# A change to a kernel

A Trainium2 kernel in Tile for eight cores. Each change is traced through the code before it is run; then its result is given, and at the end why.

## The reference

~~~python
import numpy as np
import jax
import jax.numpy as jnp
def _softmax(x, axis=-1):
    return jax.nn.softmax(x, axis=axis)
def _gelu(x):
    return jax.nn.gelu(x, approximate=True)
def _silu(x):
    return jax.nn.silu(x)
def _sigmoid(x):
    return jax.nn.sigmoid(x)
def _layernorm(x, axis=-1, eps=1e-05):
    m = jnp.mean(x, axis=axis, keepdims=True)
    v = jnp.var(x, axis=axis, keepdims=True)
    return (x - m) / jnp.sqrt(v + eps)
def _scatter_add(tgt, idx, src, axis=0):
    return tgt.at[idx].add(src)
def _segment_sum(src, seg, n):
    return jax.ops.segment_sum(src, seg, n)
kernel_name = 'mk_recurrent_d1_jaxref_r8_1aa4d4'
def setup_float32(seed: int=0):
    np.random.seed(seed)
    _w = jnp.asarray
    def _L0_attn_setup():
        import jax, jax.numpy as jnp
        import numpy as np
        DIM = 128
        DIM_HEADS = 128
        HEADS = 8
        DHEAD = DIM_HEADS // HEADS
        EPS = 1e-06
        def _l2norm(t, axis=-1):
            n = jnp.sqrt(jnp.sum(t * t, axis=axis, keepdims=True))
            return t / jnp.maximum(n, 1e-12)
        key = jax.random.key(0)
        k1, k2, k3 = jax.random.split(key, 3)
        x = jax.random.normal(k1, (8, 512, DIM), dtype=jnp.float32)
        norm_weight = jnp.ones((DIM,), dtype=jnp.float32)
        w_qkv = jax.random.normal(k2, (3 * DIM_HEADS, DIM), dtype=jnp.float32) * (1.0 / np.sqrt(DIM))
        temperature = jnp.zeros((HEADS, 1, 1), dtype=jnp.float32)
        w_out = jax.random.normal(k3, (DIM, DIM_HEADS), dtype=jnp.float32) * (1.0 / np.sqrt(DIM_HEADS))
        return {'x': x, 'norm_weight': norm_weight, 'w_qkv': w_qkv, 'temperature': temperature, 'w_out': w_out}
    _L0_attn_in = _L0_attn_setup()
    def _L0_ffn_setup():
        import jax, jax.numpy as jnp
        import numpy as np
        B, S, D, E, F = (2, 256, 128, 8, 512)
        key = jax.random.key(0)
        ks = jax.random.split(key, 4)
        return {'hidden_states': jax.random.normal(ks[0], (B, S, D), dtype=jnp.float32), 'Wr': jax.random.normal(ks[1], (D, E), dtype=jnp.float32) * (1.0 / np.sqrt(D)), 'W1': jax.random.normal(ks[2], (E, D, F), dtype=jnp.float32) * (1.0 / np.sqrt(D)), 'b1': jnp.zeros((E, F), dtype=jnp.float32), 'W2': jax.random.normal(ks[3], (E, F, D), dtype=jnp.float32) * (1.0 / np.sqrt(F)), 'b2': jnp.zeros((E, D), dtype=jnp.float32)}
    _L0_ffn_in = _L0_ffn_setup()
    _d = {'L0_attn_x': _L0_attn_in['x'], 'L0_attn_norm_weight': _L0_attn_in['norm_weight'], 'L0_attn_w_qkv': _L0_attn_in['w_qkv'], 'L0_attn_temperature': _L0_attn_in['temperature'], 'L0_attn_w_out': _L0_attn_in['w_out'], 'L0_ffn_Wr': _L0_ffn_in['Wr'], 'L0_ffn_W1': _L0_ffn_in['W1'], 'L0_ffn_b1': _L0_ffn_in['b1'], 'L0_ffn_W2': _L0_ffn_in['W2'], 'L0_ffn_b2': _L0_ffn_in['b2']}
    _x0 = _d['L0_attn_x']
    _d['L0_attn_x'] = jax.random.normal(jax.random.fold_in(jax.random.key(0), 1), (2, 1024, 128), dtype=_x0.dtype)
    del _x0
    return _d
def reference_float32(L0_attn_x, L0_attn_norm_weight, L0_attn_w_qkv, L0_attn_temperature, L0_attn_w_out, L0_ffn_Wr, L0_ffn_W1, L0_ffn_b1, L0_ffn_W2, L0_ffn_b2):
    def _L0_attn_ref(x, norm_weight, w_qkv, temperature, w_out):
        import jax, jax.numpy as jnp
        import numpy as np
        DIM = 128
        DIM_HEADS = 128
        HEADS = 8
        DHEAD = DIM_HEADS // HEADS
        EPS = 1e-06
        def _l2norm(t, axis=-1):
            n = jnp.sqrt(jnp.sum(t * t, axis=axis, keepdims=True))
            return t / jnp.maximum(n, 1e-12)
        b, n, _ = x.shape
        ms = jnp.mean(x * x, axis=-1, keepdims=True)
        xn = x * jax.lax.rsqrt(ms + EPS) * norm_weight
        qkv = jnp.einsum('bnc,oc->bno', xn, w_qkv)
        qkv = qkv.reshape(b, n, 3, HEADS, DHEAD).transpose(2, 0, 3, 4, 1)
        q, k, v = (qkv[0], qkv[1], qkv[2])
        q = _l2norm(q)
        k = _l2norm(k)
        q = q * jnp.exp(temperature)
        sim = jnp.einsum('bhin,bhjn->bhij', q, k)
        attn = jax.nn.softmax(sim, axis=-1)
        out = jnp.einsum('bhij,bhjn->bhin', attn, v)
        out = out.transpose(0, 3, 1, 2).reshape(b, n, HEADS * DHEAD)
        return jnp.einsum('bnc,oc->bno', out, w_out)
    def _L0_ffn_ref(hidden_states, Wr, W1, b1, W2, b2):
        import jax, jax.numpy as jnp
        import numpy as np
        B, S, D, E, F = (2, 256, 128, 8, 512)
        b, s, d = hidden_states.shape
        e = Wr.shape[1]
        x = hidden_states.reshape(b * s, d)
        router_logits = x @ Wr
        router_probs = jax.nn.softmax(router_logits, axis=-1)
        expert_idx = jnp.argmax(router_probs, axis=-1)
        p_max = jnp.max(router_probs, axis=-1, keepdims=True)
        def expert_mlp(w1, bb1, w2, bb2):
            h = jax.nn.gelu(x @ w1 + bb1, approximate=False)
            return h @ w2 + bb2
        outs = jax.vmap(expert_mlp)(W1, b1, W2, b2)
        onehot = jax.nn.one_hot(expert_idx, e, dtype=x.dtype)
        next_states = jnp.einsum('te,etd->td', onehot, outs)
        out = p_max * next_states
        return out.reshape(b, s, d)
    x = L0_attn_x
    xn = _layernorm(x, axis=-1)
    s = _L0_attn_ref(xn, L0_attn_norm_weight, L0_attn_w_qkv, L0_attn_temperature, L0_attn_w_out)
    g = _silu(_L0_ffn_ref(xn, L0_ffn_Wr, L0_ffn_W1, L0_ffn_b1, L0_ffn_W2, L0_ffn_b2))
    x = x + s * g
    return x
_drawn_inputs = setup_float32
def setup_float32(seed=0):
    import zlib
    import numpy as np
    out = dict(_drawn_inputs(seed))
    spreads = {'L0_attn_norm_weight': (1.0, 0.6),
     'L0_attn_temperature': (0.0, 2.0),
     'L0_ffn_b1': (0.0, 0.8),
     'L0_ffn_b2': (0.0, 0.8)}
    factors = {}
    for name, (base, spread) in spreads.items():
        noise = np.random.default_rng([zlib.crc32(name.encode()), seed]).standard_normal(out[name].shape)
        drawn = base * np.exp(spread * noise) if base else spread * noise
        out[name] = jnp.asarray(drawn.astype(out[name].dtype))
    for name, factor in factors.items():
        out[name] = (out[name] * factor).astype(out[name].dtype)
    return out
def setup_inputs():
    return {k: jnp.asarray(v).astype(jnp.bfloat16) for k, v in setup_float32(0).items()}
def reference(**inputs):
    out = reference_float32(**{k: v.astype(jnp.float32) for k, v in inputs.items()})
    return jax.tree.map(lambda v: v.astype(jnp.bfloat16), out)
~~~

## The kernel

This version passes the check below.

~~~python
from contextlib import ExitStack
from concourse import bass, mybir
from concourse.libnrt import get_dma_mask_from_physical, logical_to_physical_core_id, PhysicalAddress
F32 = mybir.dt.float32
F16 = mybir.dt.float16
BF = mybir.dt.bfloat16
I32 = mybir.dt.int32
ACT = mybir.ActivationFunctionType
ALU = mybir.AluOpType
AX = mybir.AxisListType
ENG = mybir.EngineType
NE, FF, D, C = 8, 512, 128, 64
NS = NE * C
def input_shard_spec():
    return {"L0_attn_x": ("core_a", ("core_b", "hbm"), None)}
def kernel(tc, ins, outs):
    nc = tc.nc
    x, out = ins["L0_attn_x"], outs[0]
    wr, w1, w2 = ins["L0_ffn_Wr"], ins["L0_ffn_W1"], ins["L0_ffn_W2"]
    b1, b2 = ins["L0_ffn_b1"], ins["L0_ffn_b2"]
    wqkv, wout = ins["L0_attn_w_qkv"], ins["L0_attn_w_out"]
    nw, temp = ins["L0_attn_norm_weight"], ins["L0_attn_temperature"]
    V, S, G, T = nc.vector, nc.scalar, nc.gpsimd, nc.tensor
    with (
        tc.sbuf_pool(name="wk", bufs=1) as wk,
        tc.psum_pool(name="ps", bufs=8) as psp,
        tc.manual_schedule(engines={ENG.PE, ENG.Activation, ENG.DVE, ENG.Pool, ENG.SP}),
    ):
        def mm(o, l, r, **k):
            k.setdefault("start", True)
            k.setdefault("stop", True)
            T.matmul(o, lhsT=l, rhs=r, **k)
        def psum(shape, dt, name):
            return psp.tile(shape, dt, name=name, tag="ps")
        def sb(shape, dt, name):
            return wk.tile(shape, dt, name=name)
        x_sb = sb([128, 2, D], BF, "x_sb")
        wr_sb = sb([128, NE], BF, "wr_sb")
        wq_sb = sb([128, 3, D], BF, "wq_sb")
        wo_sb = sb([64, 2, D], BF, "wo_sb")
        b1w = sb([16, FF], BF, "b1w")
        b2r = sb([NE, D], BF, "b2r")
        nw_sb = sb([128, 1], BF, "nw_sb")
        tp_sb = sb([128, 1], BF, "tp_sb")
        w1_sb = [sb([128, 2, FF], BF, f"w1_{k}") for k in range(4)]
        w2_sb = [sb([128, 2, 4, D], BF, f"w2_{k}") for k in range(4)]
        nc.sync.dma_start(out=x_sb[:], in_=x.rearrange("o (p j) d -> p (o j) d", j=2))
        nc.sync.dma_start(out=wq_sb[:], in_=wqkv.rearrange("(p t) c -> p t c", t=3))
        b1v = b1[:, :]
        nc.sync.dma_start(out=b1w[:, 0:FF - 1], in_=bass.AP(tensor=b1v.tensor, offset=b1v.offset,
                                                           ap=[[1, 2], [FF, NE], [1, FF - 1]]))
        for k in range(4):
            nc.sync.dma_start(out=w1_sb[k][:], in_=w1[2 * k:2 * k + 2].rearrange("e d f -> d e f"))
            if k == 1:
                tv = temp[:, :, 0]
                nc.sync.dma_start(out=tp_sb[:], in_=bass.AP(tensor=tv.tensor, offset=tv.offset, ap=[[1, 8], [0, 16], [1, 1]]))
        nc.sync.dma_start(out=wo_sb[:], in_=wout.rearrange("(p t) c -> p t c", t=2))
        nc.sync.dma_start(out=b2r[:], in_=b2[:, :])
        for k in range(2):
            nc.sync.dma_start(out=w2_sb[k][:], in_=w2[2 * k:2 * k + 2].rearrange("e (p c) d -> p e c d", c=4))
        NP = 33
        gall = sb([128, 8, NP], F32, "gall")
        every = sb([128, 8, 2 * D], BF, "every")
        ident = sb([128, 128], BF, "ident")
        ones = sb([128, 128], BF, "ones")
        nones = sb([128, 128], BF, "nones")
        cm = sb([128, 128], BF, "cm")
        tri = sb([128, 128], BF, "tri")
        eps = sb([128, 2], F32, "eps")
        ee = sb([128, 1], F32, "ee")
        ev = sb([128, 17], F32, "ev")
        ncap = sb([1, 1], F32, "ncap")
        G.dma_start(out=wr_sb[:], in_=wr[:, :])
        V.memset(eps[:, 0:1], 1e-5)
        V.memset(eps[:, 1:2], 1e-11)
        V.memset(ident[:], 1.0)
        V.memset(tri[:], -1.0)
        V.memset(cm[:], 1.0 / 128.0)
        V.memset(ones[:], 1.0)
        V.memset(nones[:], -1.0)
        V.memset(ee[:], 2.718281828459045)
        V.memset(ev[:], -0.5)
        V.memset(ncap[:], -float(C))
        V.memset(every[:, 1:8, :], 0.0)
        pid = V.partition_id()
        bsel = V.snap(pid - pid % 4).with_bounds(min_val=0, max_val=4)
        warm = sb([1, 2], F32, "warm")
        S.activation(warm[:, 0:1], eps[0:1, 0:1], ACT.Sqrt)
        G.affine_select(out=ident[:], in_=ident[:], compare_op=ALU.is_equal, fill=0.0, base=0,
                        pattern=[[-1, 128]], channel_multiplier=1)
        G.dma_start(out=nw_sb[:], in_=nw.rearrange("(p o) -> p o", o=1))
        base = sb([1, 2, NE], BF, "base")
        G.iota(base[:], pattern=[[0, 2], [-256, NE]], base=2048, channel_multiplier=0, allow_small_or_imprecise_dtypes=True)
        G.affine_select(out=tri[:], in_=tri[:], compare_op=ALU.is_ge, fill=0.0, base=-1,
                        pattern=[[1, 128]], channel_multiplier=-1)
        ion = sb([128, NE, C], F16, "ion")
        G.iota(ion[:], pattern=[[-256, NE], [-1, C]], base=2048, channel_multiplier=0, allow_small_or_imprecise_dtypes=True)
        eb = sb([16, 2, 2, 4, C], BF, "eb")
        def fill_eb(eng, h):
            for q in range(2):
                i0 = 8 * q + 4 * h
                eng.tensor_copy(eb[:, h, q], ident[0:16, i0:i0 + 4].rearrange("a (b o) -> a b o", o=1).broadcast_to([16, 4, C]))
        fill_eb(V, 0)
        first_exchange = ExitStack()
        cc = first_exchange.enter_context(tc.collective(replica_groups=[list(range(8))], shared_outs=[gall[:]], sems=1))
        nwf = sb([128, 1], F32, "nwf")
        G.tensor_copy(nwf[:], nw_sb[:])
        fill_eb(G, 1)
        bl8 = sb([128, 8, 16], BF, "bl8")
        G.memset(bl8[:], 1.0)
        G.affine_select(out=bl8[:], in_=bl8[:], compare_op=ALU.is_ge, fill=0.0, base=0,
                        pattern=[[-16, 8], [0, 16]], channel_multiplier=1)
        G.affine_select(out=bl8[:], in_=bl8[:], compare_op=ALU.is_ge, fill=0.0, base=15,
                        pattern=[[16, 8], [0, 16]], channel_multiplier=-1)
        pp = psum([128, 2, NE], F32, "p_p")
        pxT = psum([128, 256], BF, "p_xT")
        pw = psum([128, NE], F32, "p_w")
        mm(pw[:], cm[:], wr_sb[:])
        wrc = sb([128, 2, NE], BF, "wrc")
        wrf = sb([128, NE], F32, "wrf")
        V.tensor_tensor(wrc[:, 0, :], wr_sb[:], pw[:], ALU.subtract)
        V.tensor_tensor(wrf[:], wr_sb[:], pw[:], ALU.subtract)
        V.tensor_tensor(wrc[:, 1, :], wrf[:], wrc[:, 0, :], ALU.subtract)
        mm(pp[:], ones[0:1, :], base[:], stop=False)
        st = sb([128, 2, 6], F32, "st")
        mv = sb([128, 2, 2], F32, "mv")
        for j in range(2):
            T.transpose(pxT[:, j * 128:(j + 1) * 128], x_sb[:, j, :], ident[:])
            V.bn_stats(st[:, j, :], x_sb[:, j, :])
        xT = sb([128, 256], BF, "xT")
        S.copy(xT[:], pxT[:])
        for j in range(2):
            V.bn_aggr(mv[:, j, :], st[:, j, :])
        mean, var = mv[:, :, 0], mv[:, :, 1]
        pl = psum([128, 2, NE], F32, "p_l")
        for j in range(2):
            for i in range(2):
                mm(pl[:, j, :], xT[:, j * 128:(j + 1) * 128], wrc[:, i, :], start=i == 0, stop=i == 1)
        sd = sb([128, 2, 2], F32, "sd")
        S.activation(sd[:, 0, :], var, ACT.Sqrt, bias=eps[:, 0:1])
        S.activation(sd[:, 1, :], var, ACT.Sqrt, bias=eps[:, 1:2], scale=1.0 + 1e-6)
        pwT = psum([128, 3, D], BF, "p_wT")
        for t in range(3):
            T.transpose(pwT[:, t, :], wq_sb[:, t, :], ident[:])
        xc = sb([128, 2, D], BF, "xc")
        for j in range(2):
            V.tensor_scalar(xc[:, j, :], x_sb[:, j, :], mv[:, j, 0:1], None, ALU.subtract)
        pxc = psum([128, 256], BF, "p_xcT")
        for j in range(2):
            T.transpose(pxc[:, j * 128:(j + 1) * 128], xc[:, j, :], ident[:])
        lc = sb([128, 2, NE], F32, "lc")
        S.copy(lc[:], pl[:])
        mx = sb([128, 2, 1], F32, "mx")
        V.reduce_max(mx[:, :, 0], pl[:], axis=AX.X)
        rs = sb([128, 2, 2], F32, "rs")
        V.reciprocal(rs[:], sd[:])
        mask = sb([128, 2, NE], BF, "mask")
        V.tensor_tensor(mask[:], pl[:], mx[:].broadcast_to([128, 2, NE]), ALU.is_equal)
        wT = sb([128, 3 * D], BF, "wT")
        S.mul(wT[:].rearrange("c (p t) -> c t p", t=3), pwT[:], nwf[:])
        xcT = sb([128, 256], BF, "xcT")
        S.copy(xcT[:], pxc[:])
        mm(pp[:], tri[:], mask[:], start=False, stop=False)
        mm(pp[:, 1, :], nones[:], mask[:, 0, :], start=False)
        pct = psum([1, NE], F32, "p_ct")
        for j in range(2):
            mm(pct[:], ones[:, 0:1], mask[:, j, :], start=j == 0, stop=j == 1)
        xn = sb([128, 2, D], BF, "xn")
        for j in range(2):
            V.tensor_scalar(xn[:, j, :], xc[:, j, :], rs[:, 0, j:j + 1], None, ALU.mult)
        cd = sb([128, 2, NE], F32, "cd")
        V.tensor_tensor(cd[:], pp[:], mask[:], ALU.mult)
        code = sb([128, 2], F32, "code")
        V.reduce_max(code[:], cd[:], axis=AX.X)
        def bank(ph, h, cp):
            mm(ph[:], b1w[:, 2 * cp:FF - 1:4], eb[:, h], stop=False)
        phs = {}
        pqk = [psum([128, 2 * D], F32, f"p_qk{j}") for j in range(2)]
        phs[0, 0] = psum([128, 2, 256], F32, "ph00")
        bank(phs[0, 0], 0, 0)
        qk = sb([128, 2, 2, D], BF, "qk")
        for j in range(2):
            mm(pqk[j][:], xcT[:, j * 128:(j + 1) * 128], wT[:, 0:2 * D])
            S.mul(qk[:, j].rearrange("p t c -> p (t c)"), pqk[j][:], rs[:, 1, j:j + 1])
        over = sb([1, NE], F32, "over")
        flag = sb([1, 1], F32, "flag")
        S.activation(over[:], pct[:], ACT.Relu, bias=ncap[:], accum_out=flag[:])
        S.activation(warm[:, 1:2], eps[0:1, 0:1], ACT.Gelu)
        oh = sb([128, 2, NS], BF, "oh")
        ionf = ion[:].rearrange("p e c -> p (e c)")
        for h in range(2):
            s = slice(h * 256, h * 256 + 256)
            for j in range(2):
                V.tensor_scalar(oh[:, j, s], ionf[:, s], code[:, j:j + 1], None, ALU.is_equal)
        ly = sb([128, 2, NE], F32, "ly")
        for j in range(2):
            G.tensor_scalar(ly[:, j, :], lc[:, j, :], mx[:, j, :], rs[:, 0, j:j + 1], ALU.subtract, ALU.mult)
        tpf = sb([128, 1], F32, "tpf")
        G.tensor_copy(tpf[:], tp_sb[:])
        et = sb([128, 1], F32, "et")
        G.tensor_tensor(et[:], ee[:], tpf[:], ALU.pow)
        accd = sb([128, 2, D], BF, "accd")
        G.memset(accd[:], 0.0)
        sq = sb([128, 2, 2, D], BF, "sq")
        for j in range(2):
            V.tensor_mul(sq[:, j], qk[:, j], qk[:, j])
        def gather(ps, o_, h):
            for j in range(2):
                mm(ps[:], xn[:, j, :], o_[:, j, h * 256:(h + 1) * 256], start=j == 0, stop=j == 1)
        psel = [psum([128, 256], F32, f"p_sel{h}") for h in range(2)]
        gather(psel[0], oh, 0)
        pS = psum([128, 32], F32, "p_s")
        pN = psum([128, 33], F32, "p_n")
        for j in range(2):
            for g in range(4):
                s = slice(32 * g, 32 * g + 32)
                mm(pS[s, :], qk[:, j, 0, s], qk[:, j, 1, s], start=j == 0, stop=j == 1)
        for g in range(4):
            s = slice(32 * g, 32 * g + 32)
            for j in range(2):
                mm(pN[s, 0:32], ones[:, 0:32], sq[:, j, 1, s], start=j == 0, stop=j == 1)
        for j in range(2):
            mm(pN[:, 32:33], sq[:, j, 0, :], ones[:, 0:1], start=j == 0, stop=j == 1)
        gather(psel[1], oh, 1)
        phs[0, 1] = psum([128, 2, 256], F32, "ph01")
        bank(phs[0, 1], 0, 1)
        xs = sb([128, NS], BF, "xs")
        V.tensor_copy(xs[:, 0:256], psel[0][:])
        blk2 = sb([128, 2, 16], F32, "blk2")
        V.reduce_sum(blk2[:], bl8[:].rearrange("p (a b) j -> p b j a", b=2), axis=AX.X)
        pay = sb([128, NP], F32, "pay")
        sbk = sb([128, 2, 2, 16], F32, "sbk")
        V.tensor_tensor(sbk[:, 0], pS[:].rearrange("p (b j) -> p b j", b=2), blk2[:], ALU.mult)
        V.tensor_tensor(sbk[:, 1], pN[:, 0:32].rearrange("p (b j) -> p b j", b=2), blk2[:], ALU.mult)
        V.tensor_copy(pay[:, 32:33], pN[:, 32:33])
        V.tensor_tensor(pay[:, 0:32].rearrange("p (s j) -> p s j", s=2), sbk[:, :, 0, :], sbk[:, :, 1, :], ALU.add)
        inc = cc.remote_dma_broadcast_einops(gall[:], pay[:], remote_sem=cc.sems[0], repeat="R p f -> S p R f")
        V.tensor_copy(w2_sb[2][0:1, 0, 0, 0:1], pay[0:1, 0:1])
        nc.sync.dma_start(out=w2_sb[2][:], in_=w2[4:6].rearrange("e (p c) d -> p e c d", c=4))
        for h in range(2):
            nc.sync.dma_start(out=w2_sb[3][:, h], in_=w2[6 + h].rearrange("(p c) d -> p c d", c=4))
        V.tensor_copy(xs[:, 256:512], psel[1][:])
        cc.wait_inc(cc.sems[0], inc, acquire=[gall[:]])
        first_exchange.close()
        th = sb([128, 2, NE], F32, "th")
        S.activation(th[:], ly[:], ACT.Tanh, scale=0.5)
        ht = sb([128, 2, 4, 256], BF, "ht")
        def up(ph, ht_, xs_, h, cp):
            for q in range(2):
                c = 2 * cp + q
                for e in range(4 * h, 4 * h + 4):
                    s = slice((e - 4 * h) * C, (e - 4 * h) * C + C)
                    mm(ph[:, q, s], w1_sb[e // 2][:, e % 2, c::4], xs_[:, e * C:e * C + C], start=False,
                       stop=q == 1 and e % 4 == 3)
            S.activation(ht_[:, h, 2 * cp:2 * cp + 2, :], ph[:], ACT.Gelu)
        def transposed(po_, o_, q):
            for k in range(2):
                for j in range(2):
                    T.transpose(po_[:, k, j, :], o_[:, j, (2 * q + k) * 128:(2 * q + k + 1) * 128], ident[:])
        oht = sb([128, 4, 2, 128], BF, "oht")
        vT = sb([128, 256], BF, "vT")
        woT = sb([128, D], BF, "woT")
        up(phs[0, 0], ht, xs, 0, 0)
        up(phs[0, 1], ht, xs, 0, 1)
        phs[1, 0] = psum([128, 2, 256], F32, "ph10")
        bank(phs[1, 0], 1, 0)
        up(phs[1, 0], ht, xs, 1, 0)
        poh = [psum([128, 2, 2, 128], BF, f"p_oh{q}") for q in range(2)]
        transposed(poh[0], oh, 0)
        V.tensor_copy(oht[:, 0:2], poh[0][:])
        phs[1, 1] = psum([128, 2, 256], F32, "ph11")
        bank(phs[1, 1], 1, 1)
        up(phs[1, 1], ht, xs, 1, 1)
        S.activation(warm[:, 1:2], eps[0:1, 0:1], ACT.Silu)
        pv = psum([128, 256], F32, "p_v")
        mm(pv[:], wT[:, 2 * D:3 * D], xcT[:])
        V.tensor_copy(vT[:], pv[:])
        transposed(poh[1], oh, 1)
        pwo = psum([128, 2, 64], BF, "p_wo")
        for t in range(2):
            T.transpose(pwo[:, t, :], wo_sb[:, t, :], ident[0:64, 0:64])
        gs = sb([128, NP], F32, "gs")
        V.reduce_sum(gs[:], gall[:, bass.ds(bsel, 4), :].rearrange("p r f -> p f r"), axis=AX.X)
        n2 = sb([128, 17], F32, "n2")
        V.tensor_scalar(n2[:], gs[:, 16:33], 1e-24, None, ALU.max)
        rn = sb([128, 17], F32, "rn")
        G.tensor_tensor(rn[:], n2[:], ev[:], ALU.pow)
        sqt = sb([128, 16], F32, "sqt")
        V.tensor_scalar(sqt[:], gs[:, 0:16], et[:], 0.5, ALU.mult, ALU.mult)
        dn = sb([128, 2, NE], F32, "dn")
        ex = sb([128, 2, NE], F32, "ex")
        pm = sb([128, 2], F32, "pm")
        V.tensor_scalar(dn[:], th[:], -1.0, 1.0, ALU.mult, ALU.add)
        V.tensor_copy(woT[:].rearrange("c (p t) -> c t p", t=2), pwo[:])
        V.reciprocal(dn[:], dn[:])
        V.tensor_copy(oht[:, 2:4], poh[1][:])
        sim = sb([128, 16], F32, "sim")
        V.scalar_tensor_tensor(sim[:], sqt[:], rn[:, 16:17], rn[:, 0:16], ALU.mult, ALU.mult)
        V.scalar_tensor_tensor(ex[:], th[:], 1.0, dn[:], ALU.add, ALU.mult)
        smx = sb([128, 1], F32, "smx")
        V.reduce_max(smx[:], sim[:], axis=AX.X, negate=True)
        V.reduce_sum(pm[:], ex[:], axis=AX.X)
        tt = sb([128, 16], F32, "tt")
        S.activation(tt[:], sim[:], ACT.Tanh, bias=smx[:])
        V.reciprocal(pm[:], pm[:])
        dd = sb([128, 16], F32, "dd")
        V.tensor_scalar(dd[:], tt[:], -1.0, 1.0, ALU.mult, ALU.add)
        V.reciprocal(dd[:], dd[:])
        ex2 = sb([128, 1, 16], F32, "ex2")
        sm = sb([128, 1], F32, "sm")
        V.scalar_tensor_tensor(ex2[:, 0, :], tt[:], 1.0, dd[:], ALU.add, ALU.mult, accum_out=sm[:])
        at = sb([128, 8, 16], BF, "at")
        V.tensor_tensor(at[:], bl8[:], ex2[:].broadcast_to([128, 8, 16]), ALU.mult)
        V.reciprocal(sm[:], sm[:])
        wos = sb([128, D], BF, "wos")
        V.tensor_scalar(wos[:], woT[:], sm[:], None, ALU.mult)
        y = sb([128, 4, D], BF, "y")
        def down(po, ht_, k):
            mm(po[:], eb[0:8, k // 2, 0, (2 * k) % 4:(2 * k) % 4 + 2].rearrange("a b c -> a (b c)"), b2r[:], stop=False)
            for c in range(4):
                for h in range(2):
                    s = (2 * k + h) % 4 * C
                    mm(po[h * 64:h * 64 + 64, :], ht_[:, k // 2, c, s:s + C], w2_sb[k][:, h, c, :], start=False, stop=c == 3)
        po = []
        for k in range(3):
            po.append(psum([128, D], F32, f"po{k}"))
            down(po[k], ht, k)
            S.copy(y[:, k, :], po[k][:])
        p1 = psum([128, 128], F32, "p_t1")
        mm(p1[:], at[:].rearrange("p a b -> p (a b)"), wos[:])
        t1 = sb([128, 128], BF, "t1")
        V.tensor_copy(t1[:], p1[:])
        acc = [psum([128, D], F32, f"acc{j}") for j in range(2)]
        for j in range(2):
            mm(acc[j][:], ident[:], accd[:, j, :], stop=False)
        for k in range(3):
            for j in range(2):
                mm(acc[j][:], oht[:, k, j, :], y[:, k, :], start=False, stop=False)
        po.append(psum([128, D], F32, "po3"))
        down(po[3], ht, 3)
        S.copy(y[:, 3, :], po[3][:])
        p3 = psum([128, 2, D], F32, "p_so")
        for j in range(2):
            mm(p3[:, j, :], vT[:, j * 128:(j + 1) * 128], t1[:])
        for j in range(2):
            mm(acc[j][:], oht[:, 3, j, :], y[:, 3, :], start=False)
        g = sb([128, 2, D], BF, "g")
        o = sb([128, 2, D], BF, "o")
        for j in range(2):
            S.activation(g[:, j, :], acc[j][:], ACT.Silu, scale=pm[:, j:j + 1])
        for j in range(2):
            V.scalar_tensor_tensor(g[:, j, :], p3[:, j, :], rs[:, 1, j:j + 1], g[:, j, :], ALU.mult, ALU.mult)
        for j in range(2):
            V.tensor_add(o[:, j, :], g[:, j, :], x_sb[:, j, :])
        of = o[:].rearrange("p j d -> p (j d)")
        ov = out.rearrange("b t d -> (b t d)").rearrange("(r p f) -> p r f", r=8, p=128)
        nc.sync.dma_start(out=ov[:, 0, :], in_=of)
        with tc.collective(replica_groups=[list(range(8))], shared_outs=[every[:]], sems=2) as cc:
            for arm in tc.SwitchCoreId([ENG.Pool], n=128):
                lg = arm.logical
                first, r = lg - lg % 8, lg % 8
                def phys(q):
                    return logical_to_physical_core_id(first + q, arm.node_id_4, trn_type="TRN2")
                if r:
                    pa = PhysicalAddress.from_phys(phys(0), node_id=arm.node_id_4)
                    cc.remote_dma(every[:, r, :], of, remote_sem=cc.sems[r // 4], pid=pa.pnc, routing_id=pa.rid,
                                  dma_engine_mask=get_dma_mask_from_physical(phys(r), phys(0)))
                else:
                    cc.wait_entry_barrier(synchronizes=[every[:]])
                    for half in range(2):
                        n = sum(bin(get_dma_mask_from_physical(phys(q), phys(0))).count("1")
                                for q in range(max(1, half * 4), half * 4 + 4))
                        cc.wait_inc(cc.sems[half], n, acquire=[every[:, half * 4:half * 4 + 4, :]])
        nc.sync.dma_start(out=ov[:, 1:4, :], in_=every[:, 1:4, :])
        nc.sync.dma_start(out=ov[:, 4:8, :], in_=every[:, 4:8, :])
~~~

## The check

Each version is built for the chip and then run in the instruction-level simulator with its race detector on. The run must end, and the outputs must be finite and agree with the reference within bounds. A version can fail by a data race, a semaphore race, a deadlock, NaN or inf, wrong values, a read of memory that it has not written, or a refusal by the build. The simulator fills memory that was never written with NaN and refuses most reads of bytes that still belong to an earlier tile. Tile gives a tile its slot at its first write; tiles of one tag take their slots in the order in which the code first writes them, while other ready work may be reordered; a deadlock over slots is found when the kernel is built.

## Change 1, to the kernel above

~~~diff
--- before.py
+++ after.py
@@ -45,12 +45,14 @@
         w1_sb = [sb([128, 2, FF], BF, f"w1_{k}") for k in range(4)]
         w2_sb = [sb([128, 2, 4, D], BF, f"w2_{k}") for k in range(4)]
         nc.sync.dma_start(out=x_sb[:], in_=x.rearrange("o (p j) d -> p (o j) d", j=2))
+        nc.sync.dma_start(out=wr_sb[:], in_=wr[:, :])
         nc.sync.dma_start(out=wq_sb[:], in_=wqkv.rearrange("(p t) c -> p t c", t=3))
         b1v = b1[:, :]
-        nc.sync.dma_start(out=b1w[:, 0:FF - 1], in_=bass.AP(tensor=b1v.tensor, offset=b1v.offset,
-                                                           ap=[[1, 2], [FF, NE], [1, FF - 1]]))
         for k in range(4):
             nc.sync.dma_start(out=w1_sb[k][:], in_=w1[2 * k:2 * k + 2].rearrange("e d f -> d e f"))
+            if k == 0:
+                nc.sync.dma_start(out=b1w[:, 0:FF - 1], in_=bass.AP(tensor=b1v.tensor, offset=b1v.offset,
+                                                                   ap=[[1, 2], [FF, NE], [1, FF - 1]]))
             if k == 1:
                 tv = temp[:, :, 0]
                 nc.sync.dma_start(out=tp_sb[:], in_=bass.AP(tensor=tv.tensor, offset=tv.offset, ap=[[1, 8], [0, 16], [1, 1]]))
@@ -58,7 +60,7 @@
         nc.sync.dma_start(out=b2r[:], in_=b2[:, :])
         for k in range(2):
             nc.sync.dma_start(out=w2_sb[k][:], in_=w2[2 * k:2 * k + 2].rearrange("e (p c) d -> p e c d", c=4))
-        NP = 33
+        NP = 34
         gall = sb([128, 8, NP], F32, "gall")
         every = sb([128, 8, 2 * D], BF, "every")
         ident = sb([128, 128], BF, "ident")
@@ -68,12 +70,12 @@
         tri = sb([128, 128], BF, "tri")
         eps = sb([128, 2], F32, "eps")
         ee = sb([128, 1], F32, "ee")
-        ev = sb([128, 17], F32, "ev")
+        ev = sb([128, 2], F32, "ev")
         ncap = sb([1, 1], F32, "ncap")
-        G.dma_start(out=wr_sb[:], in_=wr[:, :])
+        G.dma_start(out=nw_sb[:], in_=nw.rearrange("(p o) -> p o", o=1))
+        V.memset(ident[:], 1.0)
         V.memset(eps[:, 0:1], 1e-5)
         V.memset(eps[:, 1:2], 1e-11)
-        V.memset(ident[:], 1.0)
         V.memset(tri[:], -1.0)
         V.memset(cm[:], 1.0 / 128.0)
         V.memset(ones[:], 1.0)
@@ -88,7 +90,6 @@
         S.activation(warm[:, 0:1], eps[0:1, 0:1], ACT.Sqrt)
         G.affine_select(out=ident[:], in_=ident[:], compare_op=ALU.is_equal, fill=0.0, base=0,
                         pattern=[[-1, 128]], channel_multiplier=1)
-        G.dma_start(out=nw_sb[:], in_=nw.rearrange("(p o) -> p o", o=1))
         base = sb([1, 2, NE], BF, "base")
         G.iota(base[:], pattern=[[0, 2], [-256, NE]], base=2048, channel_multiplier=0, allow_small_or_imprecise_dtypes=True)
         G.affine_select(out=tri[:], in_=tri[:], compare_op=ALU.is_ge, fill=0.0, base=-1,
@@ -96,58 +97,63 @@
         ion = sb([128, NE, C], F16, "ion")
         G.iota(ion[:], pattern=[[-256, NE], [-1, C]], base=2048, channel_multiplier=0, allow_small_or_imprecise_dtypes=True)
         eb = sb([16, 2, 2, 4, C], BF, "eb")
-        def fill_eb(eng, h):
+        def fill_eb(fn, h):
             for q in range(2):
                 i0 = 8 * q + 4 * h
-                eng.tensor_copy(eb[:, h, q], ident[0:16, i0:i0 + 4].rearrange("a (b o) -> a b o", o=1).broadcast_to([16, 4, C]))
-        fill_eb(V, 0)
+                fn(eb[:, h, q], ident[0:16, i0:i0 + 4].rearrange("a (b o) -> a b o", o=1).broadcast_to([16, 4, C]))
+        fill_eb(S.copy, 0)
+        bl8 = sb([128, 8], BF, "bl8")
+        G.memset(bl8[:], 1.0)
+        G.affine_select(out=bl8[:], in_=bl8[:], compare_op=ALU.is_ge, fill=0.0, base=0,
+                        pattern=[[-16, 8]], channel_multiplier=1)
+        G.affine_select(out=bl8[:], in_=bl8[:], compare_op=ALU.is_ge, fill=0.0, base=15,
+                        pattern=[[16, 8]], channel_multiplier=-1)
         first_exchange = ExitStack()
         cc = first_exchange.enter_context(tc.collective(replica_groups=[list(range(8))], shared_outs=[gall[:]], sems=1))
         nwf = sb([128, 1], F32, "nwf")
         G.tensor_copy(nwf[:], nw_sb[:])
-        fill_eb(G, 1)
-        bl8 = sb([128, 8, 16], BF, "bl8")
-        G.memset(bl8[:], 1.0)
-        G.affine_select(out=bl8[:], in_=bl8[:], compare_op=ALU.is_ge, fill=0.0, base=0,
-                        pattern=[[-16, 8], [0, 16]], channel_multiplier=1)
-        G.affine_select(out=bl8[:], in_=bl8[:], compare_op=ALU.is_ge, fill=0.0, base=15,
-                        pattern=[[16, 8], [0, 16]], channel_multiplier=-1)
+        fill_eb(G.tensor_copy, 1)
+        st = sb([128, 2, 6], F32, "st")
+        mv = sb([128, 2, 2], F32, "mv")
+        mean, var = mv[:, :, 0], mv[:, :, 1]
         pp = psum([128, 2, NE], F32, "p_p")
         pxT = psum([128, 256], BF, "p_xT")
         pw = psum([128, NE], F32, "p_w")
+        for j in range(2):
+            T.transpose(pxT[:, j * 128:(j + 1) * 128], x_sb[:, j, :], ident[:])
+            V.bn_stats(st[:, j, :], x_sb[:, j, :])
         mm(pw[:], cm[:], wr_sb[:])
+        mm(pp[:], ones[0:1, :], base[:], stop=False)
+        xT = sb([128, 256], BF, "xT")
+        S.copy(xT[:], pxT[:])
         wrc = sb([128, 2, NE], BF, "wrc")
         wrf = sb([128, NE], F32, "wrf")
+        xc = sb([128, 2, D], BF, "xc")
+        V.bn_aggr(mv[:, 0, :], st[:, 0, :])
         V.tensor_tensor(wrc[:, 0, :], wr_sb[:], pw[:], ALU.subtract)
+        V.bn_aggr(mv[:, 1, :], st[:, 1, :])
         V.tensor_tensor(wrf[:], wr_sb[:], pw[:], ALU.subtract)
+        V.tensor_scalar(xc[:, 0, :], x_sb[:, 0, :], mv[:, 0, 0:1], None, ALU.subtract)
         V.tensor_tensor(wrc[:, 1, :], wrf[:], wrc[:, 0, :], ALU.subtract)
-        mm(pp[:], ones[0:1, :], base[:], stop=False)
-        st = sb([128, 2, 6], F32, "st")
-        mv = sb([128, 2, 2], F32, "mv")
-        for j in range(2):
-            T.transpose(pxT[:, j * 128:(j + 1) * 128], x_sb[:, j, :], ident[:])
-            V.bn_stats(st[:, j, :], x_sb[:, j, :])
-        xT = sb([128, 256], BF, "xT")
-        S.copy(xT[:], pxT[:])
-        for j in range(2):
-            V.bn_aggr(mv[:, j, :], st[:, j, :])
-        mean, var = mv[:, :, 0], mv[:, :, 1]
+        V.tensor_scalar(xc[:, 1, :], x_sb[:, 1, :], mv[:, 1, 0:1], None, ALU.subtract)
+        pwT = psum([128, 3, D], BF, "p_wT")
+        for t in range(3):
+            T.transpose(pwT[:, t, :], wq_sb[:, t, :], ident[:])
         pl = psum([128, 2, NE], F32, "p_l")
         for j in range(2):
             for i in range(2):
                 mm(pl[:, j, :], xT[:, j * 128:(j + 1) * 128], wrc[:, i, :], start=i == 0, stop=i == 1)
+        pxc = psum([128, 256], BF, "p_xcT")
+        for j in range(2):
+            T.transpose(pxc[:, j * 128:(j + 1) * 128], xc[:, j, :], ident[:])
         sd = sb([128, 2, 2], F32, "sd")
         S.activation(sd[:, 0, :], var, ACT.Sqrt, bias=eps[:, 0:1])
         S.activation(sd[:, 1, :], var, ACT.Sqrt, bias=eps[:, 1:2], scale=1.0 + 1e-6)
-        pwT = psum([128, 3, D], BF, "p_wT")
-        for t in range(3):
-            T.transpose(pwT[:, t, :], wq_sb[:, t, :], ident[:])
-        xc = sb([128, 2, D], BF, "xc")
-        for j in range(2):
-            V.tensor_scalar(xc[:, j, :], x_sb[:, j, :], mv[:, j, 0:1], None, ALU.subtract)
-        pxc = psum([128, 256], BF, "p_xcT")
-        for j in range(2):
-            T.transpose(pxc[:, j * 128:(j + 1) * 128], xc[:, j, :], ident[:])
+        wT = sb([128, 3 * D], BF, "wT")
+        wTv = wT[:].rearrange("c (p t) -> c t p", t=3)
+        S.mul(wTv[:, :, 0:86], pwT[:, :, 0:86], nwf[:])
+        xcT = sb([128, 256], BF, "xcT")
+        S.copy(xcT[:], pxc[:])
         lc = sb([128, 2, NE], F32, "lc")
         S.copy(lc[:], pl[:])
         mx = sb([128, 2, 1], F32, "mx")
@@ -156,10 +162,6 @@
         V.reciprocal(rs[:], sd[:])
         mask = sb([128, 2, NE], BF, "mask")
         V.tensor_tensor(mask[:], pl[:], mx[:].broadcast_to([128, 2, NE]), ALU.is_equal)
-        wT = sb([128, 3 * D], BF, "wT")
-        S.mul(wT[:].rearrange("c (p t) -> c t p", t=3), pwT[:], nwf[:])
-        xcT = sb([128, 256], BF, "xcT")
-        S.copy(xcT[:], pxc[:])
         mm(pp[:], tri[:], mask[:], start=False, stop=False)
         mm(pp[:, 1, :], nones[:], mask[:, 0, :], start=False)
         pct = psum([1, NE], F32, "p_ct")
@@ -168,30 +170,46 @@
         xn = sb([128, 2, D], BF, "xn")
         for j in range(2):
             V.tensor_scalar(xn[:, j, :], xc[:, j, :], rs[:, 0, j:j + 1], None, ALU.mult)
+        over = sb([1, NE], F32, "over")
+        flag = sb([1, 1], F32, "flag")
+        S.activation(over[:], pct[:], ACT.Relu, bias=ncap[:], accum_out=flag[:])
         cd = sb([128, 2, NE], F32, "cd")
-        V.tensor_tensor(cd[:], pp[:], mask[:], ALU.mult)
         code = sb([128, 2], F32, "code")
-        V.reduce_max(code[:], cd[:], axis=AX.X)
+        for j in range(2):
+            V.tensor_tensor_reduce(out=cd[:, j, :], in0=pp[:, j, :], in1=mask[:, j, :], scale=1.0, scalar=0.0,
+                                   op0=ALU.mult, op1=ALU.max, accum_out=code[:, j:j + 1])
         def bank(ph, h, cp):
             mm(ph[:], b1w[:, 2 * cp:FF - 1:4], eb[:, h], stop=False)
         phs = {}
         pqk = [psum([128, 2 * D], F32, f"p_qk{j}") for j in range(2)]
+        qk = sb([128, 2, 2, D], BF, "qk")
+        for j in range(2):
+            mm(pqk[j][:], xcT[:, j * 128:(j + 1) * 128], wT[:, 0:2 * D])
+            S.mul(qk[:, j].rearrange("p t c -> p (t c)"), pqk[j][:], rs[:, 1, j:j + 1])
         phs[0, 0] = psum([128, 2, 256], F32, "ph00")
         bank(phs[0, 0], 0, 0)
-        qk = sb([128, 2, 2, D], BF, "qk")
-        for j in range(2):
-            mm(pqk[j][:], xcT[:, j * 128:(j + 1) * 128], wT[:, 0:2 * D])
-            S.mul(qk[:, j].rearrange("p t c -> p (t c)"), pqk[j][:], rs[:, 1, j:j + 1])
-        over = sb([1, NE], F32, "over")
-        flag = sb([1, 1], F32, "flag")
-        S.activation(over[:], pct[:], ACT.Relu, bias=ncap[:], accum_out=flag[:])
+        S.mul(wTv[:, :, 86:128], pwT[:, :, 86:128], nwf[:])
         S.activation(warm[:, 1:2], eps[0:1, 0:1], ACT.Gelu)
         oh = sb([128, 2, NS], BF, "oh")
         ionf = ion[:].rearrange("p e c -> p (e c)")
-        for h in range(2):
+        def one_hot(h, j):
             s = slice(h * 256, h * 256 + 256)
-            for j in range(2):
-                V.tensor_scalar(oh[:, j, s], ionf[:, s], code[:, j:j + 1], None, ALU.is_equal)
+            V.tensor_scalar(oh[:, j, s], ionf[:, s], code[:, j:j + 1], None, ALU.is_equal)
+        sq = sb([128, 2, 2, D], BF, "sq")
+        one_hot(0, 0)
+        one_hot(0, 1)
+        one_hot(1, 0)
+        for j in range(2):
+            V.tensor_mul(sq[:, j], qk[:, j], qk[:, j])
+        one_hot(1, 1)
+        own = sb([128, 2, 1], F32, "own")
+        far = sb([128, 2, 16], F32, "far")
+        onb = sb([128, 2, 16], F32, "onb")
+        G.tensor_tensor(own[:, :, 0], bl8[:, 0:2], bl8[:, 2:4], ALU.add)
+        G.tensor_tensor(own[:, :, 0], own[:, :, 0], bl8[:, 4:6], ALU.add)
+        G.tensor_tensor(own[:, :, 0], own[:, :, 0], bl8[:, 6:8], ALU.add)
+        G.tensor_scalar(far[:], own[:].broadcast_to([128, 2, 16]), 1e14, -1e14, ALU.mult, ALU.add)
+        G.tensor_scalar(onb[:], own[:].broadcast_to([128, 2, 16]), 1.0 - 1e30, 1e30, ALU.mult, ALU.add)
         ly = sb([128, 2, NE], F32, "ly")
         for j in range(2):
             G.tensor_scalar(ly[:, j, :], lc[:, j, :], mx[:, j, :], rs[:, 0, j:j + 1], ALU.subtract, ALU.mult)
@@ -199,47 +217,34 @@
         G.tensor_copy(tpf[:], tp_sb[:])
         et = sb([128, 1], F32, "et")
         G.tensor_tensor(et[:], ee[:], tpf[:], ALU.pow)
-        accd = sb([128, 2, D], BF, "accd")
-        G.memset(accd[:], 0.0)
-        sq = sb([128, 2, 2, D], BF, "sq")
-        for j in range(2):
-            V.tensor_mul(sq[:, j], qk[:, j], qk[:, j])
         def gather(ps, o_, h):
             for j in range(2):
                 mm(ps[:], xn[:, j, :], o_[:, j, h * 256:(h + 1) * 256], start=j == 0, stop=j == 1)
         psel = [psum([128, 256], F32, f"p_sel{h}") for h in range(2)]
         gather(psel[0], oh, 0)
         pS = psum([128, 32], F32, "p_s")
-        pN = psum([128, 33], F32, "p_n")
+        pN = psum([128, 2], F32, "p_n")
         for j in range(2):
             for g in range(4):
                 s = slice(32 * g, 32 * g + 32)
                 mm(pS[s, :], qk[:, j, 0, s], qk[:, j, 1, s], start=j == 0, stop=j == 1)
-        for g in range(4):
-            s = slice(32 * g, 32 * g + 32)
+        for t in range(2):
             for j in range(2):
-                mm(pN[s, 0:32], ones[:, 0:32], sq[:, j, 1, s], start=j == 0, stop=j == 1)
-        for j in range(2):
-            mm(pN[:, 32:33], sq[:, j, 0, :], ones[:, 0:1], start=j == 0, stop=j == 1)
+                mm(pN[:, t:t + 1], sq[:, j, t, :], ones[:, 0:1], start=j == 0, stop=j == 1)
         gather(psel[1], oh, 1)
-        phs[0, 1] = psum([128, 2, 256], F32, "ph01")
-        bank(phs[0, 1], 0, 1)
-        xs = sb([128, NS], BF, "xs")
-        V.tensor_copy(xs[:, 0:256], psel[0][:])
-        blk2 = sb([128, 2, 16], F32, "blk2")
-        V.reduce_sum(blk2[:], bl8[:].rearrange("p (a b) j -> p b j a", b=2), axis=AX.X)
         pay = sb([128, NP], F32, "pay")
-        sbk = sb([128, 2, 2, 16], F32, "sbk")
-        V.tensor_tensor(sbk[:, 0], pS[:].rearrange("p (b j) -> p b j", b=2), blk2[:], ALU.mult)
-        V.tensor_tensor(sbk[:, 1], pN[:, 0:32].rearrange("p (b j) -> p b j", b=2), blk2[:], ALU.mult)
-        V.tensor_copy(pay[:, 32:33], pN[:, 32:33])
-        V.tensor_tensor(pay[:, 0:32].rearrange("p (s j) -> p s j", s=2), sbk[:, :, 0, :], sbk[:, :, 1, :], ALU.add)
+        V.tensor_tensor(pay[:, 0:32], pS[:], far[:].rearrange("p b j -> p (b j)"), ALU.add)
+        V.tensor_copy(pay[:, 32:34], pN[:])
         inc = cc.remote_dma_broadcast_einops(gall[:], pay[:], remote_sem=cc.sems[0], repeat="R p f -> S p R f")
         V.tensor_copy(w2_sb[2][0:1, 0, 0, 0:1], pay[0:1, 0:1])
         nc.sync.dma_start(out=w2_sb[2][:], in_=w2[4:6].rearrange("e (p c) d -> p e c d", c=4))
         for h in range(2):
             nc.sync.dma_start(out=w2_sb[3][:, h], in_=w2[6 + h].rearrange("(p c) d -> p c d", c=4))
-        V.tensor_copy(xs[:, 256:512], psel[1][:])
+        xs = sb([128, NS], BF, "xs")
+        for h in range(2):
+            V.tensor_copy(xs[:, h * 256:h * 256 + 256], psel[h][:])
+        accd = sb([128, 2, D], BF, "accd")
+        G.memset(accd[:], 0.0)
         cc.wait_inc(cc.sems[0], inc, acquire=[gall[:]])
         first_exchange.close()
         th = sb([128, 2, NE], F32, "th")
@@ -260,60 +265,67 @@
         oht = sb([128, 4, 2, 128], BF, "oht")
         vT = sb([128, 256], BF, "vT")
         woT = sb([128, D], BF, "woT")
+        poh = [psum([128, 2, 2, 128], BF, f"p_oh{q}") for q in range(2)]
+        transposed(poh[0], oh, 0)
+        V.tensor_copy(oht[:, 0:2], poh[0][:])
         up(phs[0, 0], ht, xs, 0, 0)
+        phs[0, 1] = psum([128, 2, 256], F32, "ph01")
+        bank(phs[0, 1], 0, 1)
         up(phs[0, 1], ht, xs, 0, 1)
         phs[1, 0] = psum([128, 2, 256], F32, "ph10")
         bank(phs[1, 0], 1, 0)
         up(phs[1, 0], ht, xs, 1, 0)
-        poh = [psum([128, 2, 2, 128], BF, f"p_oh{q}") for q in range(2)]
-        transposed(poh[0], oh, 0)
-        V.tensor_copy(oht[:, 0:2], poh[0][:])
         phs[1, 1] = psum([128, 2, 256], F32, "ph11")
         bank(phs[1, 1], 1, 1)
         up(phs[1, 1], ht, xs, 1, 1)
-        S.activation(warm[:, 1:2], eps[0:1, 0:1], ACT.Silu)
         pv = psum([128, 256], F32, "p_v")
         mm(pv[:], wT[:, 2 * D:3 * D], xcT[:])
-        V.tensor_copy(vT[:], pv[:])
-        transposed(poh[1], oh, 1)
         pwo = psum([128, 2, 64], BF, "p_wo")
         for t in range(2):
             T.transpose(pwo[:, t, :], wo_sb[:, t, :], ident[0:64, 0:64])
-        gs = sb([128, NP], F32, "gs")
-        V.reduce_sum(gs[:], gall[:, bass.ds(bsel, 4), :].rearrange("p r f -> p f r"), axis=AX.X)
-        n2 = sb([128, 17], F32, "n2")
-        V.tensor_scalar(n2[:], gs[:, 16:33], 1e-24, None, ALU.max)
-        rn = sb([128, 17], F32, "rn")
-        G.tensor_tensor(rn[:], n2[:], ev[:], ALU.pow)
-        sqt = sb([128, 16], F32, "sqt")
-        V.tensor_scalar(sqt[:], gs[:, 0:16], et[:], 0.5, ALU.mult, ALU.mult)
+        transposed(poh[1], oh, 1)
         dn = sb([128, 2, NE], F32, "dn")
         ex = sb([128, 2, NE], F32, "ex")
         pm = sb([128, 2], F32, "pm")
+        cf = sb([128, 2], F32, "cf")
         V.tensor_scalar(dn[:], th[:], -1.0, 1.0, ALU.mult, ALU.add)
+        V.reciprocal(dn[:], dn[:])
+        V.scalar_tensor_tensor(ex[:], th[:], 1.0, dn[:], ALU.add, ALU.mult)
+        V.reduce_sum(pm[:], ex[:], axis=AX.X)
+        gs = sb([128, NP], F32, "gs")
+        n2 = sb([128, 2], F32, "n2")
+        rn = sb([128, 2], F32, "rn")
+        V.reduce_sum(gs[:, 32:34], gall[:, bass.ds(bsel, 4), 32:34].rearrange("p r f -> p f r"), axis=AX.X)
+        V.tensor_scalar(n2[:], gs[:, 32:34], 1e-24, None, ALU.max)
+        G.tensor_tensor(rn[:], n2[:], ev[:], ALU.pow)
+        V.reduce_sum(gs[:, 0:32], gall[:, bass.ds(bsel, 4), 0:32].rearrange("p r f -> p f r"), axis=AX.X)
+        V.reciprocal(pm[:], pm[:])
+        hp = sb([128, 2], F32, "hp")
+        V.tensor_scalar(hp[:], pm[:], 0.5, None, ALU.mult)
+        V.tensor_tensor(cf[:], hp[:], rs[:, 1, :], ALU.mult)
+        V.tensor_copy(vT[:], pv[:])
         V.tensor_copy(woT[:].rearrange("c (p t) -> c t p", t=2), pwo[:])
-        V.reciprocal(dn[:], dn[:])
+        rk = sb([128, 32], F32, "rk")
+        V.transpose(rk[:], rn[:, 1:2].broadcast_to([128, 32]))
+        rq = sb([128, 1], F32, "rq")
+        V.tensor_scalar(rq[:], rn[:, 0:1], et[:], 0.5, ALU.mult, ALU.mult)
+        sim = sb([128, 32], F32, "sim")
+        smx = sb([128, 2], F32, "smx")
+        V.tensor_tensor_reduce(out=sim[:], in0=gs[:, 0:32], in1=rk[:], scale=rq[:], scalar=-3e38, op0=ALU.mult,
+                               op1=ALU.max, accum_out=smx[:, 0:1])
+        V.tensor_scalar(smx[:, 1:2], smx[:, 0:1], -1.0, None, ALU.mult)
+        tt = sb([128, 32], F32, "tt")
+        S.activation(tt[:], sim[:], ACT.Tanh, bias=smx[:, 1:2])
         V.tensor_copy(oht[:, 2:4], poh[1][:])
-        sim = sb([128, 16], F32, "sim")
-        V.scalar_tensor_tensor(sim[:], sqt[:], rn[:, 16:17], rn[:, 0:16], ALU.mult, ALU.mult)
-        V.scalar_tensor_tensor(ex[:], th[:], 1.0, dn[:], ALU.add, ALU.mult)
-        smx = sb([128, 1], F32, "smx")
-        V.reduce_max(smx[:], sim[:], axis=AX.X, negate=True)
-        V.reduce_sum(pm[:], ex[:], axis=AX.X)
-        tt = sb([128, 16], F32, "tt")
-        S.activation(tt[:], sim[:], ACT.Tanh, bias=smx[:])
-        V.reciprocal(pm[:], pm[:])
-        dd = sb([128, 16], F32, "dd")
-        V.tensor_scalar(dd[:], tt[:], -1.0, 1.0, ALU.mult, ALU.add)
+        dd = sb([128, 32], F32, "dd")
+        V.scalar_tensor_tensor(dd[:], tt[:], -1.0, onb[:].rearrange("p b j -> p (b j)"), ALU.mult, ALU.add)
         V.reciprocal(dd[:], dd[:])
-        ex2 = sb([128, 1, 16], F32, "ex2")
+        ex2 = sb([128, 32], F32, "ex2")
         sm = sb([128, 1], F32, "sm")
-        V.scalar_tensor_tensor(ex2[:, 0, :], tt[:], 1.0, dd[:], ALU.add, ALU.mult, accum_out=sm[:])
-        at = sb([128, 8, 16], BF, "at")
-        V.tensor_tensor(at[:], bl8[:], ex2[:].broadcast_to([128, 8, 16]), ALU.mult)
+        V.scalar_tensor_tensor(ex2[:], tt[:], 1.0, dd[:], ALU.add, ALU.mult, accum_out=sm[:])
         V.reciprocal(sm[:], sm[:])
-        wos = sb([128, D], BF, "wos")
-        V.tensor_scalar(wos[:], woT[:], sm[:], None, ALU.mult)
+        at = sb([128, 32], BF, "at")
+        V.tensor_scalar(at[:], ex2[:], sm[:], None, ALU.mult)
         y = sb([128, 4, D], BF, "y")
         def down(po, ht_, k):
             mm(po[:], eb[0:8, k // 2, 0, (2 * k) % 4:(2 * k) % 4 + 2].rearrange("a b c -> a (b c)"), b2r[:], stop=False)
@@ -322,34 +334,37 @@
                     s = (2 * k + h) % 4 * C
                     mm(po[h * 64:h * 64 + 64, :], ht_[:, k // 2, c, s:s + C], w2_sb[k][:, h, c, :], start=False, stop=c == 3)
         po = []
-        for k in range(3):
+        acc = []
+        for k in range(4):
             po.append(psum([128, D], F32, f"po{k}"))
             down(po[k], ht, k)
             S.copy(y[:, k, :], po[k][:])
-        p1 = psum([128, 128], F32, "p_t1")
-        mm(p1[:], at[:].rearrange("p a b -> p (a b)"), wos[:])
-        t1 = sb([128, 128], BF, "t1")
-        V.tensor_copy(t1[:], p1[:])
         acc = [psum([128, D], F32, f"acc{j}") for j in range(2)]
         for j in range(2):
             mm(acc[j][:], ident[:], accd[:, j, :], stop=False)
         for k in range(3):
             for j in range(2):
                 mm(acc[j][:], oht[:, k, j, :], y[:, k, :], start=False, stop=False)
-        po.append(psum([128, D], F32, "po3"))
-        down(po[3], ht, 3)
-        S.copy(y[:, 3, :], po[3][:])
-        p3 = psum([128, 2, D], F32, "p_so")
-        for j in range(2):
-            mm(p3[:, j, :], vT[:, j * 128:(j + 1) * 128], t1[:])
+        p1 = psum([128, 128], F32, "p_t1")
+        for g in range(4):
+            s = slice(32 * g, 32 * g + 32)
+            mm(p1[s, :], at[s, :], woT[s, :])
+        t1 = sb([128, 128], BF, "t1")
+        V.tensor_copy(t1[:], p1[:])
         for j in range(2):
             mm(acc[j][:], oht[:, 3, j, :], y[:, 3, :], start=False)
-        g = sb([128, 2, D], BF, "g")
+        p3 = [psum([128, D], F32, f"p_so{j}") for j in range(2)]
+        for j in range(2):
+            mm(p3[j][:], vT[:, j * 128:(j + 1) * 128], t1[:])
+        tz = sb([128, 2, D], F32, "tz")
+        g = sb([128, 2, D], F32, "g")
         o = sb([128, 2, D], BF, "o")
         for j in range(2):
-            S.activation(g[:, j, :], acc[j][:], ACT.Silu, scale=pm[:, j:j + 1])
-        for j in range(2):
-            V.scalar_tensor_tensor(g[:, j, :], p3[:, j, :], rs[:, 1, j:j + 1], g[:, j, :], ALU.mult, ALU.mult)
+            S.activation(tz[:, j, :], acc[j][:], ACT.Tanh, scale=hp[:, j:j + 1])
+        for j in range(2):
+            V.scalar_tensor_tensor(tz[:, j, :], tz[:, j, :], 1.0, acc[j][:], ALU.add, ALU.mult)
+        for j in range(2):
+            V.scalar_tensor_tensor(g[:, j, :], p3[j][:], cf[:, j:j + 1], tz[:, j, :], ALU.mult, ALU.mult)
         for j in range(2):
             V.tensor_add(o[:, j, :], g[:, j, :], x_sb[:, j, :])
         of = o[:].rearrange("p j d -> p (j d)")
~~~

### Trace

1. Hunks in order.
- Loads: `wr_sb` moves from `G` to `nc.sync`. `b1w` moves behind `w1_0`, and `nw_sb` moves earlier on `G`.
- Exchange width: `NP` becomes 34, with `gall`, `pay`, `gs` following it. `ev` shrinks to `[128, 2]`.
- `fill_eb` takes a function. `bl8` shrinks to `[128, 8]` and is built earlier.
- LayerNorm and router lines are reordered, and `wT` is written in two parts (0:86, 86:128).
- `code` now comes from `tensor_tensor_reduce`. The bank and one-hot order changes.
- New `own`, `far`, `onb` come from `bl8`. `pN` becomes `[128, 2]`, and `pay` takes all 32 columns of `pS` plus `far`.
- `poh[0]` is written before the `up` calls, and `ph01` later.
- The head softmax runs over 32 columns with `rk`, `rq`, `sim`, `smx`, `dd`, `ex2`, `at`. `cf` and `hp` are new.
- `p1` is four 32-row matmuls, `p3` is two tiles, and the last Silu becomes a Tanh form.

2. Are the moved loads complete before use? `wr_sb` still has one writer, and `pw` and `wrc` read it under that name. The largest source offset of `b1w` is 1 + 7·512 + 510 = 4095, the last element of 8·512. `bank` reads columns up to 510, and 511 are written. `nw_sb` is read by `nwf` later. These close.

3. Does the first part of `wT` cover what `pqk` reads? The flat column is 3p + t, so p = 0..85 fills columns 0..257, and `wT[:, 0:2 * D]` needs 0..255. The part 86:128 fills 258..383 before `pv` reads 256..383, whose first two columns come from p = 85. All 384 columns have a writer.

4. Do eight PSUM slots suffice? First writes run pxT, pw, pp, pwT, pl, pxc, pct, pqk0, which take eight slots. The ninth, pqk1, can take pxT's slot, since `xT` is copied earlier. ph00 can take pw's, released by the two subtractions. pwT is held until the second `S.mul`, which follows the qk copies on ACT and waits for nothing later on PE. psel0, pS, pN and psel1 find pp, pl, pxc and pct or pqk slots, whose last readers precede. poh0 is copied by `V` after the `xs` copies.

5. The later slots: pv, pwo and poh1 stay held while po0..po3 are written. The `V` lines that read them wait on `gall` and `rn`, neither of which needs a po tile. `tt` on ACT stands before the y copies and needs only `sim` and `smx[:, 1:2]`. With the three held and four po tiles, seven are live. acc0 takes the eighth, and acc1 takes a slot freed by a copy that PE does not block. No cycle appears.

6. Does the mask hold the right polarity? After both selects, `bl8[p, a]` is 1 for 16a ≤ p ≤ 16a + 15. `own[p, b]` sums a = b, b+2, b+4, b+6, so it is 1 when (p // 16) % 2 == b. For p = 0 it is (1, 0), for p = 17 it is (0, 1), and for p = 127 it is (0, 1). Group g of `pS` has heads 2g and 2g+1 in its two 16-column halves, so own = 1 marks the partition's own head.

7. `far` is `own * 1e14 - 1e14`. It is 0 on the own head exactly, and -1e14 elsewhere. The sum over four cores is about -4e14 off the head. Multiplied by `rk` and `rq`, it stays strongly negative and finite, so Tanh gives -1 there. The own-head values pass unchanged. This part works.

8. What does `onb` hold on the own head? The line is `G.tensor_scalar(onb[:], own[:]..., 1.0 - 1e30, 1e30, ALU.mult, ALU.add)`. The denominator line is `dd = tt * -1.0 + onb`, which replaces the former `1 - tt`, so the own head needs 1. The spacing of doubles near 1e30 is about 1.4e14, so `1.0 - 1e30` is exactly -1e30 before the kernel is built. In fp32 the spacing is wider still. For own = 1 the result is -1e30 + 1e30 = 0, not 1. For own = 0 it is 1e30.

9. Follow the zero through one row, p = 0. `smx[:, 0:1]` is the maximum of the row of `sim` taken over all 32 columns. The off-head entries are hugely negative, so the maximum is an own-head entry, say column m. `smx[:, 1:2]` is its exact negation. ACT forms `sim + bias` as one fused multiply-add, as the ScalarE page of the Trainium skill states, so column m gives exactly 0 and Tanh gives 0. Then `dd[m] = -0 + 0 = 0`, and `V.reciprocal(dd[:], dd[:])` gives an infinity. `ex2[m] = (0 + 1) * inf` is infinite, and `sm` is infinite or NaN. If infinite, its reciprocal is 0 and `at[m] = inf * 0` is NaN. Every partition has such a column.

10. Might later lines hide it? `at` is the stationary operand of `p1`, copied to `t1`, multiplied into `p3`, then into `g` and `o`. No select or clamp intervenes, so NaN reaches the output.

11. Remaining places. `V.transpose` of `rn[:, 1:2]` broadcast to 32 works on 32×32 blocks (the VectorE page), giving rk[p, j] = rn[32g + j], as the 32-column layout needs. The four `p1` matmuls use row tile g and quadrant g of one bank. The PSUM page's measured collision is per bank × quadrant, though the guide it quotes forbids different row tiles in one bank at once. That is a possible race, but it comes after `at` already holds NaN. `cf` = 0.5·pm·rs with (1 + tanh(z/2))·acc equals the Silu product. `tensor_tensor_reduce` on `pp` has one PSUM input, which is legal.

12. Weighing: the certain fault is `onb` being 0 where 1 is required, giving a reciprocal of zero on every schedule. It arises before the possible row-tile conflict in `p1`, and no build refusal or slot cycle was found before it. The forecast is non-finite values, first in `dd`.

Verdict before the run: it produces NaN or inf (chance of passing: 4 in 100).

### Result

The version produced NaN or inf.

~~~text
concourse.bass_interp.WorkerFailure: Worker process crashed during simulation: 1 (exit code 1), 2 (exit code 1), 3 (exit code 1), 4 (exit code 1), 5 (exit code 1), 6 (exit code 1), 7 (exit code 1), 8 (exit code 1)
Worker 1 raised bass_rust.NonfiniteError: dd_407 has 128 nonfinite elements, 3.125%
(The other workers' errors are in this exception's `raised`, and on stderr.)
~~~

## Trying a fix

Steps 8 and 9 found this. The 128 nonfinite elements of `dd_407`, 3.125% of 128 × 32 = 4096, are one per partition: the maximum's column. `onb` must be exactly 1 on the own head and huge elsewhere; `far`, exactly 0 or -1e14, can supply both.

~~~diff
--- before.py
+++ after.py
@@ -210,5 +210,5 @@
         G.tensor_tensor(own[:, :, 0], own[:, :, 0], bl8[:, 6:8], ALU.add)
         G.tensor_scalar(far[:], own[:].broadcast_to([128, 2, 16]), 1e14, -1e14, ALU.mult, ALU.add)
-        G.tensor_scalar(onb[:], own[:].broadcast_to([128, 2, 16]), 1.0 - 1e30, 1e30, ALU.mult, ALU.add)
+        G.tensor_scalar(onb[:], far[:], -1e14, 1.0, ALU.mult, ALU.add)
         ly = sb([128, 2, NE], F32, "ly")
         for j in range(2):
~~~

On the own head `onb` becomes 0 · -1e14 + 1 = 1, so `dd` is `1 - tt` again and at least 1 before its reciprocal. Elsewhere it is about 1e28, finite in fp32, and `tt + 1` is 0. No tile or slot is added. The four `p1` row tiles, writing separate quadrants of one bank, remain the main unseen risk, with the fused reduction's scale next; both seem likelier to pass. Chance of passing: 80 in 100.

The patched version passed the check.

The run confirms that `onb` built from `far` removes the nonfinite values with the outputs in bounds; it was not run on a chip. The patch cures the fault and gives up nothing of the change. The cause's "must be exactly 1 on the own head and huge elsewhere" is too strong in its second half: off the head `tt + 1` is 0, so a plain 1 would serve there too.

## Why change 1 failed

The rule is arithmetic in the code: a term far below the spacing of floats near a large constant vanishes when it is folded into that constant, so `1.0 - 1e30` is -1e30 and the 1 is lost. The removed softmax used `V.tensor_scalar(dd[:], tt[:], -1.0, 1.0, ...)`, which held the 1 exactly.

On a chip the result would be harmed as well: every own-head column divides by `-tt` instead of `1 - tt`, so the weights are wrong whatever a reciprocal of zero returns. A chip run: not run.

The trace in hindsight. The forecast before the first run was right, and steps 8 and 9 decided it. Step 11 left open `p1`, whose four matmuls use different row tiles in one bank. The patched version has the same matmuls and the simulator accepted them, which settles nothing about the chip. They write different quadrants, while the quoted guide speaks of the whole bank.

To carry over. When a mask is built as own * a + b with a huge b, evaluate both cases in floating point: a small term folded into the large constant vanishes. Then follow the result to any reciprocal, especially where a softmax maximum gives an exact zero.
